# A change to a kernel

A Trainium2 kernel in raw Bass. Each change is traced through the code before it is run; then its result is given, and at the end why.

## The inputs

The reference program's inputs, by name, type and shape:

~~~text
x: float32 [4, 512, 512]
ctx_2048: float32 [4, 64, 512]
mask_BxS2_bk0: bool [4, 64]
L0_attn_Wq: float32 [2048, 512]
L0_attn_Wk: float32 [512, 512]
L0_attn_Wv: float32 [512, 512]
L0_attn_Wo: float32 [512, 2048]
L0_ffn_router_weight: float32 [8, 512]
L0_ffn_router_bias: float32 [8]
L0_ffn_gate_up_proj: float32 [8, 512, 1024]
L0_ffn_gate_up_proj_bias: float32 [8, 1024]
L0_ffn_down_proj: float32 [8, 512, 512]
L0_ffn_down_proj_bias: float32 [8, 512]
~~~

## The kernel

This version passes the check below. Parts that the changes do not touch are left out, as marked.

~~~python
from contextlib import ExitStack
import numpy as np
import concourse.bass as bass
from concourse import mybir
F32 = mybir.dt.float32
F32R = mybir.dt.float32r
U32 = mybir.dt.uint32
U8 = mybir.dt.uint8
ALU = mybir.AluOpType
ACT = mybir.ActivationFunctionType
AX = mybir.AxisListType
P = 128
B, L, D = 4, 512, 512
T = B * L
TT = T // P
DC = D // P
HQ, HKV, HD = 32, 8, 64
G = HQ // HKV
QB = L // P
MEM = 64
E, I = 8, 512
IB = I // P
EPS = 1e-5
NEG = -3.0e38
MASKED = -1e30
ALPHA, LIMIT = 1.702, 7.0
GROUPS = HKV
HEADS = B * G
PASSES = ((0, 0), (0, 1), (1, 0))
P_AT = [0, P, 3 * P, 6 * P]
P_LEN = 10 * P
PT_ZERO = 4 * P
PT_AT = [0, 5 * P, 9 * P, 8 * P]
PT_LEN = 12 * P
UNITS = [[(0, 0), (0, 1), (0, 2), (0, 3)], [(1, 1), (1, 2), (1, 3), (3, 3)], [(2, 2), (2, 3)]]
UNIT_PT = [0, PT_AT[1], PT_AT[2]]
def wait(eng, sem, value):
    if isinstance(value, int) and value <= 0:
        return
    eng.wait_ge(sem, value)
def ln_stats(nc, dve, s, pre, t, src, stats, mv, var_eps):
    k = t % 2
    nc.vector.bn_stats(stats[:, k, :], src).then_inc(s[pre + "stat_done"], 1)
    dve.wait_ge(s[pre + "stat_done"], t + 1)
    wait(dve, s[pre + "norm_done"], t - 1)
    nc.vector.bn_aggr(mv[:, k, :], stats[:, k, :]).then_inc(s[pre + "aggr_done"], 1)
    dve.wait_ge(s[pre + "aggr_done"], t + 1)
    nc.vector.tensor_scalar(var_eps[:, k:k + 1], mv[:, k, 1:2], EPS, None, ALU.add).then_inc(s[pre + "eps_done"], 1)
def ln_rstd(nc, pool, s, pre, t, var_eps, half, rstd):
    k = t % 2
    pool.wait_ge(s[pre + "eps_done"], t + 1)
    nc.gpsimd.tensor_tensor(rstd[:, k:k + 1], var_eps[:, k:k + 1], half[:, :], ALU.pow).then_inc(s[pre + "rstd_done"], 1)
def ln_norm(nc, dve, s, pre, t, src, dst, mv, rstd):
    k = t % 2
    dve.wait_ge(s[pre + "rstd_done"], t + 1)
    nc.vector.tensor_scalar(dst, src, mv[:, k, 0:1], rstd[:, k:k + 1], ALU.subtract, ALU.mult).then_inc(s[pre + "norm_done"], 1)
def decoder_layer(nc, x, ctx, mem_mask, wq, wk, wv, wo, router_w, router_b, gu_w, gu_b, down_w, down_b,
                  cos_t, sin_t, causal_t, ident_t, iota_t, out):
    stack = ExitStack()
    with stack:
        def sb(name, shape, dt=F32):
            return stack.enter_context(nc.sbuf_tensor(name, shape, dt))
        def sem(name):
            return stack.enter_context(nc.semaphore(name))
        x_res = sb("x_res", [P, TT, D])
        xn = [sb("xn_hi", [P, DC, T], F32R), sb("xn_lo", [P, DC, T], F32R)]
        ident = sb("ident", [P, P])
        stats = sb("stats", [P, 2, 6])
        mv = sb("mv", [P, 2, 2])
        var_eps = sb("var_eps", [P, 2])
        half = sb("half", [P, 1])
        rstd = sb("rstd", [P, 2])
        bank = [stack.enter_context(nc.psum_tensor(f"bank{i}", [P, 512], F32)) for i in range(8)]
# ... lines 74 to 76 left out
        def sa(name, shape, dt=F32):
            return attn.enter_context(nc.sbuf_tensor(name, shape, dt))
# ... lines 79 to 101 left out
        ln_out = probs
        S_BANK, T_BANK, O_BANK, PJ_BANK, WO_BANK = bank[0:3], bank[3:5], bank[5], bank[6], bank[7]
# ... lines 104 to 110 left out
        def settled(eng):
            eng.nop(nofuse=True)
# ... lines 113 to 243 left out
        def act_split(dst, src, sem_):
            nc.scalar.activation(dst, src, ACT.Copy).then_inc(sem_, 1)
# ... lines 246 to 329 left out
        def dve_lo(dst, src, hi, sem_):
            nc.vector.tensor_tensor(dst, src, hi.bitcast(F32), ALU.subtract).then_inc(sem_, 1)
# ... lines 332 to 466 left out
        with nc.Block() as block:
# ... lines 468 to 535 left out
            def _(dve):
# ... lines 537 to 543 left out
                for t in range(TT + 1):
# ... lines 545 to 547 left out
                    if t >= 1:
                        wait(dve, s["lnt_done"], t - 2)
                        ln_norm(nc, dve, s, "", t - 1, x_res[:, t - 1, :], ln_out[:, (t - 1) % 2, 0:D], mv, rstd)
# ... lines 551 to 574 left out
            def _(pool):
                nc.gpsimd.memset(half[:, :], -0.5).then_inc(s["half_done"], 1)
                pool.wait_ge(s["half_done"], 1)
                for t in range(TT):
                    ln_rstd(nc, pool, s, "", t, var_eps, half, rstd)
# ... lines 580 to 593 left out
        def st(name, shape, dt=F32):
            return stack.enter_context(nc.sbuf_tensor(name, shape, dt))
        ctx_raw = st("ctx_raw", [P, B, D])
        ctx_hi = st("ctx_hi", [P, B, D], F32R)
        ctx_lo = st("ctx_lo", [P, B, D], F32R)
        ctx_t = st("ctx_t", [P, B, DC, MEM])
        mask_u8 = st("mask_u8", [P, B * MEM], U8)
        mask_f = st("mask_f", [P, B, MEM])
        mask_scale = st("mask_scale", [P, B, MEM])
        mask_add = st("mask_add", [P, B, MEM])
        valid = st("valid", [P, B])
        ln_t = st("ln_t", [P, 2, D])
        ln_h = st("ln_h", [P, 2, D])
        xt = st("xt", [P, DC, P])
        mv_h = st("mv_h", [P, 2, 2])
        var_eps_h = st("var_eps_h", [P, 2])
        rstd_h = st("rstd_h", [P, 2])
        stats_h = st("stats_h", [P, 2, 6])
        m_sc = st("m_sc", [P, MEM])
        m_neg = st("m_neg", [P, 3])
        m_inv = st("m_inv", [P, 2])
        a_st = st("a_st", [P, P], F32R)
        rw_raw = st("rw_raw", [E, D])
        rw_t = st("rw_t", [P, DC, 2 * E], F32R)
        rb = st("rb", [P, E])
        iota = st("iota", [P, E])
        logits = st("logits", [P, 2, E])
        top = st("top", [P, 8])
        top_at = st("top_at", [P, 8], U32)
        top_f = st("top_f", [P, 2])
        gate2 = st("gate2", [P, 6])
        pick = st("pick", [P, 2, E])
        share = st("share", [P, TT, E])
# ... lines 627 to 629 left out
        gu_raw = st("gu_raw", [P, 2, DC, 2 * P])
# ... lines 631 to 634 left out
        bias = st("bias", [P, 2, 2])
# ... lines 636 to 640 left out
        for pre in ("m_", "h_"):
            names2 += [pre + e for e in ("stat_done", "aggr_done", "eps_done", "rstd_done", "norm_done")]
        names2 += ["mem_in", "mask_in", "rw_in", "small_in", "bd_in", "ctx_hi_done", "ctx_lo_done", "ctx_tr", "ctx_t_done",
# ... lines 644 to 647 left out
                   "share_e_done",
# ... lines 649 to 651 left out
        UNITS_E = E * IB
        STEPS = IB * B
        def pe_setup2(pe):
            pe.wait_ge(z["mem_in"], 32)
            for b in range(B):
                for c in range(DC):
                    last = nc.tensor.transpose(bank[b % 2][:, 2 * P * (b // 2) + c * MEM:2 * P * (b // 2) + (c + 1) * MEM],
                                               ctx_raw[0:MEM, b, c * P:(c + 1) * P], ident[0:MEM, 0:MEM])
            last.then_inc(z["ctx_tr"], 1)
            pe.wait_ge(z["rw_in"], 16)
            for c in range(DC):
                last = nc.tensor.transpose(bank[2][:, c * E:(c + 1) * E], rw_raw[:, c * P:(c + 1) * P], ident[0:E, 0:E])
            last.then_inc(z["rw_tr"], 1)
        M_TR, M_SC, A_TR, A_OUT, H_TR, H_LOG, S_TR, S_OUT = bank
        def pe_a(pe, t):
            b = t // QB
            pe.wait_ge(z["m_norm_done"], t + 1)
            wait(pe, z["mt_done"], t)
            for c in range(DC):
                last = nc.tensor.transpose(M_TR[:, c * P:(c + 1) * P], ln_t[:, t % 2, c * P:(c + 1) * P], ident[:, :])
            last.then_inc(z["mt_tr"], 1)
            pe.wait_ge(z["mt_done"], t + 1)
            wait(pe, z["m1"], t)
            for c in range(DC):
                last = nc.tensor.matmul(M_SC[:, 0:MEM], xt[:, c, :], ctx_t[:, b, c, :], start=(c == 0), stop=(c == DC - 1))
            last.then_inc(z["msc_done"], 1)
        def pe_b(pe, t):
            b = t // QB
            pe.wait_ge(z["mexp_done"], t + 1)
            wait(pe, z["at_lo"], t)
            nc.tensor.transpose(A_TR[0:MEM, 0:P], m_sc[:, :], ident[:, :]).then_inc(z["at_tr"], 1)
            pe.wait_ge(z["at_lo"], t + 1)
            wait(pe, z["x_mem"], t)
            nc.tensor.matmul(A_OUT[:, :], a_st[:, :], ctx_hi[:, b, :], start=True, stop=False)
            nc.tensor.matmul(A_OUT[:, :], a_st[:, :], ctx_lo[:, b, :], start=False, stop=True).then_inc(z["read_done"], 1)
        def pe_c(pe, t):
            pe.wait_ge(z["h_norm_done"], t + 1)
            wait(pe, z["ht_lo"], t)
            for c in range(DC):
                last = nc.tensor.transpose(H_TR[:, c * P:(c + 1) * P], ln_h[:, t % 2, c * P:(c + 1) * P], ident[:, :])
            last.then_inc(z["ht_tr"], 1)
            pe.wait_ge(z["ht_lo"], t + 1)
            wait(pe, z["l2"], t)
            for a in range(2):
                for c in range(DC):
                    last = nc.tensor.matmul(H_LOG[:, 0:2 * E], xn[a][:, c, t * P:(t + 1) * P], rw_t[:, c, :],
                                            start=(a == 0 and c == 0), stop=(a == 1 and c == DC - 1))
            last.then_inc(z["log_done"], 1)
        def pe_d(pe, t):
            pe.wait_ge(z["share_done"], t + 1)
            wait(pe, z["st_done"], t)
            nc.tensor.transpose(S_TR[0:E, 0:P], share[:, t, :], ident[:, :]).then_inc(z["st_tr"], 1)
            pe.wait_ge(z["st_done"], t + 1)
            wait(pe, z["x_bias"], t)
            nc.tensor.matmul(S_OUT[:, :], share_t[:, :], down_bias[:, :], start=True, stop=True).then_inc(z["bias_mm"], 1)
        def act_a(act, t):
            act.wait_ge(z["mt_tr"], t + 1)
            wait(act, z["msc_done"], t)
            nc.scalar.activation(xt[:, :, :], M_TR[:, :].rearrange("p (c n) -> p c n", c=DC), ACT.Copy).then_inc(z["mt_done"], 1)
        def act_b(act, t):
            act.wait_ge(z["m3"], t + 1)
            nc.scalar.activation(m_sc[:, :], m_sc[:, :], ACT.Exp, bias=m_neg[:, 1:2], accum_out=m_neg[:, 2:3]).then_inc(z["mexp_done"], 1)
            act.wait_ge(z["at_tr"], t + 1)
            wait(act, z["read_done"], t)
            act_split(a_st[0:MEM, :], A_TR[0:MEM, 0:P], z["at_hi"])
        def act_c(act, t):
            act.wait_ge(z["ht_tr"], t + 1)
            act_split(xn[0][:, :, t * P:(t + 1) * P], H_TR[:, :].rearrange("p (c n) -> p c n", c=DC), z["ht_hi"])
            act.wait_ge(z["diff_done"], t + 1)
            nc.scalar.activation(gate2[:, 1:2], gate2[:, 0:1], ACT.Exp).then_inc(z["gexp_done"], 1)
        def act_d(act, t):
            act.wait_ge(z["st_tr"], t + 1)
            wait(act, z["bias_mm"], t)
            nc.scalar.activation(share_t[:, :], S_TR[0:E, 0:P], ACT.Copy).then_inc(z["st_done"], 1)
        def dve_b1(dve, t):
            b = t // QB
            dve.wait_ge(z["msc_done"], t + 1)
            wait(dve, z["at_tr"], t)
            nc.vector.tensor_tensor(m_sc[:, :], M_SC[:, 0:MEM], mask_scale[:, b, :], ALU.mult).then_inc(z["m1"], 1)
            dve.wait_ge(z["m1"], t + 1)
            nc.vector.tensor_tensor_reduce(out=m_sc[:, :], in0=m_sc[:, :], in1=mask_add[:, b, :], scale=1.0, scalar=NEG,
                                           op0=ALU.add, op1=ALU.max, accum_out=m_neg[:, 0:1]).then_inc(z["m2"], 1)
            dve.wait_ge(z["m2"], t + 1)
            nc.vector.tensor_scalar(m_neg[:, 1:2], m_neg[:, 0:1], -1.0, None, ALU.mult).then_inc(z["m3"], 1)
        def dve_b2(dve, t):
            b = t // QB
            dve.wait_ge(z["mexp_done"], t + 1)
            nc.vector.reciprocal(m_inv[:, 0:1], m_neg[:, 2:3]).then_inc(z["msum_inv"], 1)
            dve.wait_ge(z["msum_inv"], t + 1)
            nc.vector.tensor_tensor(m_inv[:, 1:2], m_inv[:, 0:1], valid[:, b:b + 1], ALU.mult).then_inc(z["m_inv_done"], 1)
            dve.wait_ge(z["at_hi"], t + 1)
            nc.vector.tensor_tensor(a_st[MEM:P, :], A_TR[0:MEM, 0:P], a_st[0:MEM, :].bitcast(F32), ALU.subtract).then_inc(z["at_lo"], 1)
        def dve_b3(dve, t):
            dve.wait_ge(z["read_done"], t + 1)
            dve.wait_ge(z["m_inv_done"], t + 1)
            nc.vector.scalar_tensor_tensor(out=x_res[:, t, :], in0=A_OUT[:, :], scalar=m_inv[:, 1:2], in1=x_res[:, t, :],
                                           op0=ALU.mult, op1=ALU.add).then_inc(z["x_mem"], 1)
        def dve_c1(dve, t):
            dve.wait_ge(z["ht_hi"], t + 1)
            dve_lo(xn[1][:, :, t * P:(t + 1) * P], H_TR[:, :].rearrange("p (c n) -> p c n", c=DC), xn[0][:, :, t * P:(t + 1) * P], z["ht_lo"])
        def dve_c2(dve, t):
            dve.wait_ge(z["log_done"], t + 1)
            nc.vector.tensor_tensor(logits[:, 0, :], H_LOG[:, 0:E], rb[:, :], ALU.add).then_inc(z["l1"], 1)
            dve.wait_ge(z["l1"], t + 1)
            nc.vector.tensor_tensor(logits[:, 1, :], H_LOG[:, E:2 * E], logits[:, 0, :], ALU.add).then_inc(z["l2"], 1)
            dve.wait_ge(z["l2"], t + 1)
            nc.vector.max(top[:, :], logits[:, 1, :]).then_inc(z["top_done"], 1)
            dve.wait_ge(z["top_done"], t + 1)
            nc.vector.tensor_tensor(gate2[:, 0:1], top[:, 1:2], top[:, 0:1], ALU.subtract).then_inc(z["diff_done"], 1)
            nc.vector.max_index(top_at[:, :], top[:, :], logits[:, 1, :]).then_inc(z["topi_done"], 1)
            dve.wait_ge(z["topi_done"], t + 1)
            nc.vector.tensor_copy(top_f[:, :], top_at[:, 0:2]).then_inc(z["topf_done"], 1)
            dve.wait_ge(z["gexp_done"], t + 1)
            nc.vector.tensor_scalar(gate2[:, 2:3], gate2[:, 1:2], 1.0, None, ALU.add).then_inc(z["g1"], 1)
            dve.wait_ge(z["g1"], t + 1)
            nc.vector.reciprocal(gate2[:, 3:4], gate2[:, 2:3]).then_inc(z["g2"], 1)
            dve.wait_ge(z["g2"], t + 1)
            nc.vector.tensor_tensor(gate2[:, 4:5], gate2[:, 3:4], gate2[:, 1:2], ALU.mult).then_inc(z["g3"], 1)
            dve.wait_ge(z["topf_done"], t + 1)
            dve.wait_ge(z["g3"], t + 1)
            for k in range(2):
                nc.vector.tensor_scalar(pick[:, k, :], iota[:, :], top_f[:, k:k + 1], gate2[:, 3 + k:4 + k], ALU.is_equal, ALU.mult).then_inc(z["p1"], 1)
            dve.wait_ge(z["p1"], 2 * t + 2)
            nc.vector.tensor_tensor(share[:, t, :], pick[:, 0, :], pick[:, 1, :], ALU.add).then_inc(z["share_done"], 1)
        def dve_d(dve, t):
            dve.wait_ge(z["bias_mm"], t + 1)
            nc.vector.tensor_tensor(x_res[:, t, :], S_OUT[:, :], x_res[:, t, :], ALU.add).then_inc(z["x_bias"], 1)
# ... lines 779 to 792 left out
        def act_weights(act, e, ib):
            k, u = ib % 2, IB * e + ib
            act.wait_ge(z[f"gu_in{k}"], raw_in(ib, e))
            wait(act, z["dn_mm"], 4 * B * (u - 1))
            act_split(gu[0][:, k, :, :, :].rearrange("p c s i -> p c i s"), gu_raw[:, k, :, :].rearrange("p c (i s) -> p c i s", s=2), z["gu_hi_done"])
            act_split(dn[0][:, k, :], dn_raw[:, k, :], z["dn_hi_done"])
        def pool_weights(pool, e, ib):
            k, u = ib % 2, IB * e + ib
            pool.wait_ge(z[f"gu_in{k}"], raw_in(ib, e))
            pool.wait_ge(z["gu_hi_done"], u + 1)
            nc.gpsimd.tensor_tensor(gu[1][:, k, :, :, :].rearrange("p c s i -> p c i s"), gu_raw[:, k, :, :].rearrange("p c (i s) -> p c i s", s=2),
                                    gu[0][:, k, :, :, :].rearrange("p c s i -> p c i s").bitcast(F32), ALU.subtract).then_inc(z["gu_lo_done"], 1)
            pool.wait_ge(z["dn_hi_done"], u + 1)
            nc.gpsimd.tensor_tensor(dn[1][:, k, :], dn_raw[:, k, :], dn[0][:, k, :].bitcast(F32), ALU.subtract).then_inc(z["dn_lo_done"], 1)
# ... lines 807 to 874 left out
        def pe_expert(pe, e, final):
            for st_ in range(STEPS):
                if st_ + 1 < STEPS:
                    pe_gu(pe, e, st_ + 1)
                elif not final:
                    pe_gu(pe, e + 1, 0)
                pe_dn(pe, e, st_)
        def act_expert(act, e, final):
            for st_ in range(STEPS):
                if st_ + 1 < STEPS:
                    act_step(act, e, st_ + 1)
                elif not final:
                    act_step(act, e + 1, 0)
                if st_ % B == 1 and not (final and st_ // B == IB - 1):
                    act_weights(act, *next_unit(e, st_ // B))
        def dve_expert(dve, e, final):
            wait(dve, z["x_moe"], QB * STEPS * e)
            nc.vector.tensor_copy(share_e[:, :, :], share_of(e)).then_inc(z["share_e_done"], 1)
# ... lines 893 to 910 left out
        def pool_expert(pool, e, final):
            for ib in range(IB):
                if not (final and ib == IB - 1):
                    pool_weights(pool, *next_unit(e, ib))
        with nc.Block() as block:
            @block.sync
            def _(sp):
# ... lines 918 to 930 left out
                for b in range(B):
                    sp.wait_ge(z["x_moe"], QB * (E * STEPS - B + b + 1))
                    sp.dma_start(outr[:, b * QB:(b + 1) * QB, :], x_res[:, b * QB:(b + 1) * QB, :]).then_inc(z["out_done"], 16)
                sp.wait_ge(z["out_done"], 16 * B)
            @block.tensor
            def _(pe):
                pe_setup2(pe)
                pe.wait_ge(z["ctx_t_done"], 2)
                pe.wait_ge(z["ctx_lo_done"], 1)
                pe.wait_ge(z["rw_lo_done"], 1)
                pe.wait_ge(z["bd_in"], 16)
                for t in range(TT + 3):
                    if t < TT:
                        pe_a(pe, t)
                    if 1 <= t < TT + 1:
                        pe_b(pe, t - 1)
                    if 2 <= t < TT + 2:
                        pe_c(pe, t - 2)
                    if t >= 3:
                        pe_d(pe, t - 3)
                pe.wait_ge(z["x_bias"], TT)
                pe_gu(pe, 0, 0)
                pe_expert(pe, 0, False)
                with pe.Fori(1, E - 1) as e:
                    pe_expert(pe, e, False)
                pe_expert(pe, E - 1, True)
            @block.scalar
            def _(act):
                act.wait_ge(z["mem_in"], 32)
                act_split(ctx_hi[:, :, :], ctx_raw[:, :, :], z["ctx_hi_done"])
                act.wait_ge(z["ctx_tr"], 1)
                for k in range(2):
                    for half_ in range(2):
                        done = nc.scalar.activation(ctx_t[:, k + 2 * half_, :, :], bank[k][:, 2 * P * half_:2 * P * (half_ + 1)].rearrange("p (c m) -> p c m", c=DC), ACT.Copy)
                    done.then_inc(z["ctx_t_done"], 1)
                act.wait_ge(z["rw_tr"], 1)
                act_split(rw_t[:, :, 0:E], bank[2][:, 0:DC * E].rearrange("p (c e) -> p c e", c=DC), z["rw_hi_done"])
                for t in range(TT + 3):
                    if t < TT:
                        act_a(act, t)
                    if 1 <= t < TT + 1:
                        act_b(act, t - 1)
                    if 2 <= t < TT + 2:
                        act_c(act, t - 2)
                    if t >= 3:
                        act_d(act, t - 3)
                act_weights(act, 0, 0)
# ... lines 978 to 983 left out
            def _(dve):
                dve.wait_ge(z["mask_in"], 16)
                nc.vector.tensor_copy(mask_f[:, :, :], mask_u8[:, :].rearrange("p (b m) -> p b m", b=B)).then_inc(z["mask_f_done"], 1)
                dve.wait_ge(z["mask_f_done"], 1)
                nc.vector.tensor_scalar(mask_scale[:, :, :], mask_f[:, :, :], float(np.float32(1.0) / np.sqrt(np.float32(D))), None, ALU.mult).then_inc(z["mask_tab"], 1)
                nc.vector.tensor_scalar(mask_add[:, :, :], mask_f[:, :, :], -1.0, -MASKED, ALU.add, ALU.mult).then_inc(z["mask_tab"], 1)
                nc.vector.reduce_max(valid[:, :], mask_f[:, :, :], AX.X).then_inc(z["mask_tab"], 1)
                dve.wait_ge(z["ctx_hi_done"], 1)
                dve_lo(ctx_lo[:, :, :], ctx_raw[:, :, :], ctx_hi[:, :, :], z["ctx_lo_done"])
                dve.wait_ge(z["rw_hi_done"], 1)
                dve_lo(rw_t[:, :, E:2 * E], bank[2][:, 0:DC * E].rearrange("p (c e) -> p c e", c=DC), rw_t[:, :, 0:E], z["rw_lo_done"])
                dve.wait_ge(z["mask_tab"], 3)
                dve.wait_ge(z["small_in"], 32)
                for t in range(TT + 3):
                    a, b_, c_, d_ = t < TT, 1 <= t < TT + 1, 2 <= t < TT + 2, t >= 3
                    if a:
                        ln_stats(nc, dve, z, "m_", t, x_res[:, t, :], stats, mv, var_eps)
                    if c_:
                        ln_stats(nc, dve, z, "h_", t - 2, x_res[:, t - 2, :], stats_h, mv_h, var_eps_h)
                    if b_:
                        dve_b1(dve, t - 1)
                    if a:
                        wait(dve, z["mt_tr"], t - 1)
                        ln_norm(nc, dve, z, "m_", t, x_res[:, t, :], ln_t[:, t % 2, :], mv, rstd)
                    if c_:
                        wait(dve, z["ht_tr"], t - 3)
                        ln_norm(nc, dve, z, "h_", t - 2, x_res[:, t - 2, :], ln_h[:, t % 2, :], mv_h, rstd_h)
                    if b_:
                        dve_b2(dve, t - 1)
                    if c_:
                        dve_c1(dve, t - 2)
                    if b_:
                        dve_b3(dve, t - 1)
                        dve.wait_ge(z["x_mem"], t)
                    if c_:
                        dve_c2(dve, t - 2)
                    if d_:
                        dve_d(dve, t - 3)
                dve.wait_ge(z["share_done"], TT)
                dve_bias(dve, 0, 0)
                dve_gu(dve, 0, 0)
                dve_act(dve, 0, 0)
                dve_al(dve, 0, 0)
                dve_expert(dve, 0, False)
# ... lines 1028 to 1031 left out
            def _(pool):
                for t in range(TT + 2):
                    if t < TT:
                        ln_rstd(nc, pool, z, "m_", t, var_eps, half, rstd)
                    if t >= 2:
                        ln_rstd(nc, pool, z, "h_", t - 2, var_eps_h, half, rstd_h)
                pool_weights(pool, 0, 0)
                pool_expert(pool, 0, False)
                with pool.Fori(1, E - 1) as e:
                    pool_expert(pool, e, False)
                pool_expert(pool, E - 1, True)
_INS = ["x", "ctx_2048", "mask_BxS2_bk0", "L0_attn_Wq", "L0_attn_Wk", "L0_attn_Wv", "L0_attn_Wo",
# ... lines 1044 to 1053 left out
    iota = np.broadcast_to(np.arange(E, dtype=np.float32), (P, E)).copy()
    return {"cos": cos, "sin": sin, "causal": causal, "ident": np.eye(P, dtype=np.float32), "iota": iota}
def kernel(**inputs):
# ... lines 1057 to 1065 left out
    for name, a in arrays.items():
        args.append(nc.dram_tensor(name, a.shape, mybir.dt.from_np(a.dtype), kind="ExternalInput").ap())
    out = nc.dram_tensor("out", (B, L, D), F32, kind="ExternalOutput").ap()
# ... lines 1069 to 1072 left out
~~~

## The check

Each version is built for the chip and then run in the instruction-level simulator with its race detector on. The run must end, and the outputs must be finite and agree with the reference within bounds. A version can fail by a data race, a semaphore race, a deadlock, NaN or inf, wrong values, a read of memory that it has not written, or a refusal by the build. The simulator fills memory that was never written with NaN and refuses most reads of bytes that still belong to an earlier tile.

## Change 1, to the kernel above

~~~diff
--- before.py
+++ after.py
@@ -46,14 +46,12 @@
     nc.vector.bn_aggr(mv[:, k, :], stats[:, k, :]).then_inc(s[pre + "aggr_done"], 1)
     dve.wait_ge(s[pre + "aggr_done"], t + 1)
     nc.vector.tensor_scalar(var_eps[:, k:k + 1], mv[:, k, 1:2], EPS, None, ALU.add).then_inc(s[pre + "eps_done"], 1)
-def ln_rstd(nc, pool, s, pre, t, var_eps, half, rstd):
+def ln_norm(nc, pool, s, pre, t, src, dst, mv, var_eps, half, rstd):
     k = t % 2
     pool.wait_ge(s[pre + "eps_done"], t + 1)
     nc.gpsimd.tensor_tensor(rstd[:, k:k + 1], var_eps[:, k:k + 1], half[:, :], ALU.pow).then_inc(s[pre + "rstd_done"], 1)
-def ln_norm(nc, dve, s, pre, t, src, dst, mv, rstd):
-    k = t % 2
-    dve.wait_ge(s[pre + "rstd_done"], t + 1)
-    nc.vector.tensor_scalar(dst, src, mv[:, k, 0:1], rstd[:, k:k + 1], ALU.subtract, ALU.mult).then_inc(s[pre + "norm_done"], 1)
+    pool.wait_ge(s[pre + "rstd_done"], t + 1)
+    nc.gpsimd.tensor_scalar(dst, src, mv[:, k, 0:1], rstd[:, k:k + 1], ALU.subtract, ALU.mult).then_inc(s[pre + "norm_done"], 1)
 def decoder_layer(nc, x, ctx, mem_mask, wq, wk, wv, wo, router_w, router_b, gu_w, gu_b, down_w, down_b,
                   cos_t, sin_t, causal_t, ident_t, iota_t, out):
     stack = ExitStack()
@@ -545,9 +543,6 @@
                     if t < TT:
                         dve.wait_ge(s[f"x_in{t // QB}"], 16)
                         ln_stats(nc, dve, s, "", t, x_res[:, t, :], stats, mv, var_eps)
-                    if t >= 1:
-                        wait(dve, s["lnt_done"], t - 2)
-                        ln_norm(nc, dve, s, "", t - 1, x_res[:, t - 1, :], ln_out[:, (t - 1) % 2, 0:D], mv, rstd)
                     if t >= 3:
                         ln_lo(t - 3)
                     if t == 6:
@@ -576,7 +571,8 @@
                 nc.gpsimd.memset(half[:, :], -0.5).then_inc(s["half_done"], 1)
                 pool.wait_ge(s["half_done"], 1)
                 for t in range(TT):
-                    ln_rstd(nc, pool, s, "", t, var_eps, half, rstd)
+                    wait(pool, s["lnt_done"], t - 1)
+                    ln_norm(nc, pool, s, "", t, x_res[:, t, :], ln_out[:, t % 2, 0:D], mv, var_eps, half, rstd)
                 pool.wait_ge(s["const_in"], 48)
                 for r in range(3):
                     pool_rope(pool, 0, r, 0)
@@ -609,9 +605,9 @@
         var_eps_h = st("var_eps_h", [P, 2])
         rstd_h = st("rstd_h", [P, 2])
         stats_h = st("stats_h", [P, 2, 6])
-        m_sc = st("m_sc", [P, MEM])
-        m_neg = st("m_neg", [P, 3])
-        m_inv = st("m_inv", [P, 2])
+        m_sc = st("m_sc", [P, 2, MEM])
+        m_neg = st("m_neg", [P, 2, 3])
+        m_inv = st("m_inv", [P, 2, 2])
         a_st = st("a_st", [P, P], F32R)
         rw_raw = st("rw_raw", [E, D])
         rw_t = st("rw_t", [P, DC, 2 * E], F32R)
@@ -627,6 +623,7 @@
         share_e = st("share_e", [P, TT, 1])
         share_t = st("share_t", [E, P])
         down_bias = st("down_bias", [E, D])
+        bias_out = st("bias_out", [P, 2, D])
         gu_raw = st("gu_raw", [P, 2, DC, 2 * P])
         dn_raw = st("dn_raw", [P, 2, D])
         bias_raw = st("bias_raw", [P, 2, 2])
@@ -645,51 +642,58 @@
                    "mt_tr", "mt_done", "msc_done", "m1", "m2", "m3", "mexp_done", "msum_inv", "m_inv_done", "at_tr", "at_hi", "at_lo",
                    "read_done", "x_mem", "ht_tr", "ht_hi", "ht_lo", "log_done", "l1", "l2", "top_done", "topi_done", "diff_done",
                    "gexp_done", "g1", "g2", "g3", "topf_done", "p1", "share_done", "st_tr", "st_done", "bias_mm", "x_bias",
-                   "share_e_done",
+                   "share_e_done", "bias_out_done",
                    "gu_in0", "gu_in1", "gu_hi_done", "gu_lo_done", "dn_hi_done", "dn_lo_done", "bias_done", "gu_mm", "gate_done", "up_done",
                    "sig_done", "glu_done", "act_done", "ah_done", "al_done", "dn_mm", "x_moe", "out_done"]
         z = {name: sem("z_" + name) for name in names2}
         UNITS_E = E * IB
         STEPS = IB * B
-        def pe_setup2(pe):
+        M_TR, M_SC, A_TR, A_OUT, H_TR, H_LOG, S_TR, S_OUT = bank
+        def pe_setup(pe):
             pe.wait_ge(z["mem_in"], 32)
             for b in range(B):
                 for c in range(DC):
-                    last = nc.tensor.transpose(bank[b % 2][:, 2 * P * (b // 2) + c * MEM:2 * P * (b // 2) + (c + 1) * MEM],
-                                               ctx_raw[0:MEM, b, c * P:(c + 1) * P], ident[0:MEM, 0:MEM])
+                    at = 2 * P * (b // 2) + c * MEM
+                    last = nc.tensor.transpose((S_TR, S_OUT)[b % 2][:, at:at + MEM], ctx_raw[0:MEM, b, c * P:(c + 1) * P], ident[0:MEM, 0:MEM])
             last.then_inc(z["ctx_tr"], 1)
             pe.wait_ge(z["rw_in"], 16)
             for c in range(DC):
-                last = nc.tensor.transpose(bank[2][:, c * E:(c + 1) * E], rw_raw[:, c * P:(c + 1) * P], ident[0:E, 0:E])
+                last = nc.tensor.transpose(A_TR[:, c * E:(c + 1) * E], rw_raw[:, c * P:(c + 1) * P], ident[0:E, 0:E])
             last.then_inc(z["rw_tr"], 1)
-        M_TR, M_SC, A_TR, A_OUT, H_TR, H_LOG, S_TR, S_OUT = bank
-        def pe_a(pe, t):
-            b = t // QB
+        def pe_m_trans(pe, t):
             pe.wait_ge(z["m_norm_done"], t + 1)
             wait(pe, z["mt_done"], t)
             for c in range(DC):
                 last = nc.tensor.transpose(M_TR[:, c * P:(c + 1) * P], ln_t[:, t % 2, c * P:(c + 1) * P], ident[:, :])
             last.then_inc(z["mt_tr"], 1)
+        def pe_m_scores(pe, t):
+            if t == 0:
+                pe.wait_ge(z["ctx_t_done"], 2)
             pe.wait_ge(z["mt_done"], t + 1)
             wait(pe, z["m1"], t)
             for c in range(DC):
-                last = nc.tensor.matmul(M_SC[:, 0:MEM], xt[:, c, :], ctx_t[:, b, c, :], start=(c == 0), stop=(c == DC - 1))
+                last = nc.tensor.matmul(M_SC[:, 0:MEM], xt[:, c, :], ctx_t[:, t // QB, c, :], start=(c == 0), stop=(c == DC - 1))
             last.then_inc(z["msc_done"], 1)
-        def pe_b(pe, t):
-            b = t // QB
+        def pe_a_trans(pe, t):
+            if t == 0:
+                pe.wait_ge(z["rw_lo_done"], 1)
             pe.wait_ge(z["mexp_done"], t + 1)
             wait(pe, z["at_lo"], t)
-            nc.tensor.transpose(A_TR[0:MEM, 0:P], m_sc[:, :], ident[:, :]).then_inc(z["at_tr"], 1)
+            nc.tensor.transpose(A_TR[0:MEM, 0:P], m_sc[:, t % 2, :], ident[:, :]).then_inc(z["at_tr"], 1)
+        def pe_read(pe, t):
+            if t == 0:
+                pe.wait_ge(z["ctx_lo_done"], 1)
             pe.wait_ge(z["at_lo"], t + 1)
             wait(pe, z["x_mem"], t)
-            nc.tensor.matmul(A_OUT[:, :], a_st[:, :], ctx_hi[:, b, :], start=True, stop=False)
-            nc.tensor.matmul(A_OUT[:, :], a_st[:, :], ctx_lo[:, b, :], start=False, stop=True).then_inc(z["read_done"], 1)
-        def pe_c(pe, t):
+            nc.tensor.matmul(A_OUT[:, :], a_st[:, :], ctx_hi[:, t // QB, :], start=True, stop=False)
+            nc.tensor.matmul(A_OUT[:, :], a_st[:, :], ctx_lo[:, t // QB, :], start=False, stop=True).then_inc(z["read_done"], 1)
+        def pe_h_trans(pe, t):
             pe.wait_ge(z["h_norm_done"], t + 1)
             wait(pe, z["ht_lo"], t)
             for c in range(DC):
                 last = nc.tensor.transpose(H_TR[:, c * P:(c + 1) * P], ln_h[:, t % 2, c * P:(c + 1) * P], ident[:, :])
             last.then_inc(z["ht_tr"], 1)
+        def pe_logits(pe, t):
             pe.wait_ge(z["ht_lo"], t + 1)
             wait(pe, z["l2"], t)
             for a in range(2):
@@ -697,85 +701,117 @@
                     last = nc.tensor.matmul(H_LOG[:, 0:2 * E], xn[a][:, c, t * P:(t + 1) * P], rw_t[:, c, :],
                                             start=(a == 0 and c == 0), stop=(a == 1 and c == DC - 1))
             last.then_inc(z["log_done"], 1)
-        def pe_d(pe, t):
+        def pe_s_trans(pe, t):
+            if t == 0:
+                pe.wait_ge(z["ctx_t_done"], 2)
             pe.wait_ge(z["share_done"], t + 1)
             wait(pe, z["st_done"], t)
             nc.tensor.transpose(S_TR[0:E, 0:P], share[:, t, :], ident[:, :]).then_inc(z["st_tr"], 1)
+        def pe_bias(pe, t):
+            if t == 0:
+                pe.wait_ge(z["bd_in"], 16)
             pe.wait_ge(z["st_done"], t + 1)
-            wait(pe, z["x_bias"], t)
+            wait(pe, z["bias_out_done"], t)
             nc.tensor.matmul(S_OUT[:, :], share_t[:, :], down_bias[:, :], start=True, stop=True).then_inc(z["bias_mm"], 1)
-        def act_a(act, t):
+        def act_mt(act, t):
             act.wait_ge(z["mt_tr"], t + 1)
             wait(act, z["msc_done"], t)
             nc.scalar.activation(xt[:, :, :], M_TR[:, :].rearrange("p (c n) -> p c n", c=DC), ACT.Copy).then_inc(z["mt_done"], 1)
-        def act_b(act, t):
+        def act_m_exp(act, t):
             act.wait_ge(z["m3"], t + 1)
-            nc.scalar.activation(m_sc[:, :], m_sc[:, :], ACT.Exp, bias=m_neg[:, 1:2], accum_out=m_neg[:, 2:3]).then_inc(z["mexp_done"], 1)
+            k = t % 2
+            nc.scalar.activation(m_sc[:, k, :], m_sc[:, k, :], ACT.Exp, bias=m_neg[:, k, 1:2], accum_out=m_neg[:, k, 2:3]).then_inc(z["mexp_done"], 1)
+        def act_at(act, t):
             act.wait_ge(z["at_tr"], t + 1)
             wait(act, z["read_done"], t)
             act_split(a_st[0:MEM, :], A_TR[0:MEM, 0:P], z["at_hi"])
-        def act_c(act, t):
+        def act_ht(act, t):
             act.wait_ge(z["ht_tr"], t + 1)
             act_split(xn[0][:, :, t * P:(t + 1) * P], H_TR[:, :].rearrange("p (c n) -> p c n", c=DC), z["ht_hi"])
+        def act_gate_exp(act, t):
             act.wait_ge(z["diff_done"], t + 1)
             nc.scalar.activation(gate2[:, 1:2], gate2[:, 0:1], ACT.Exp).then_inc(z["gexp_done"], 1)
-        def act_d(act, t):
+        def act_share_t(act, t):
             act.wait_ge(z["st_tr"], t + 1)
             wait(act, z["bias_mm"], t)
             nc.scalar.activation(share_t[:, :], S_TR[0:E, 0:P], ACT.Copy).then_inc(z["st_done"], 1)
-        def dve_b1(dve, t):
-            b = t // QB
-            dve.wait_ge(z["msc_done"], t + 1)
-            wait(dve, z["at_tr"], t)
-            nc.vector.tensor_tensor(m_sc[:, :], M_SC[:, 0:MEM], mask_scale[:, b, :], ALU.mult).then_inc(z["m1"], 1)
-            dve.wait_ge(z["m1"], t + 1)
-            nc.vector.tensor_tensor_reduce(out=m_sc[:, :], in0=m_sc[:, :], in1=mask_add[:, b, :], scale=1.0, scalar=NEG,
-                                           op0=ALU.add, op1=ALU.max, accum_out=m_neg[:, 0:1]).then_inc(z["m2"], 1)
-            dve.wait_ge(z["m2"], t + 1)
-            nc.vector.tensor_scalar(m_neg[:, 1:2], m_neg[:, 0:1], -1.0, None, ALU.mult).then_inc(z["m3"], 1)
-        def dve_b2(dve, t):
-            b = t // QB
-            dve.wait_ge(z["mexp_done"], t + 1)
-            nc.vector.reciprocal(m_inv[:, 0:1], m_neg[:, 2:3]).then_inc(z["msum_inv"], 1)
-            dve.wait_ge(z["msum_inv"], t + 1)
-            nc.vector.tensor_tensor(m_inv[:, 1:2], m_inv[:, 0:1], valid[:, b:b + 1], ALU.mult).then_inc(z["m_inv_done"], 1)
+        def act_bias_out(act, t):
+            act.wait_ge(z["bias_mm"], t + 1)
+            wait(act, z["x_bias"], t - 1)
+            nc.scalar.activation(bias_out[:, t % 2, :], S_OUT[:, :], ACT.Copy).then_inc(z["bias_out_done"], 1)
+        def dve_scores_and_top(dve, tm, th):
+            m, h = tm is not None, th is not None
+            if h:
+                dve.wait_ge(z["log_done"], th + 1)
+                nc.vector.tensor_tensor(logits[:, 0, :], H_LOG[:, 0:E], rb[:, :], ALU.add).then_inc(z["l1"], 1)
+            if m:
+                b, k = tm // QB, tm % 2
+                dve.wait_ge(z["msc_done"], tm + 1)
+                wait(dve, z["at_tr"], tm - 1)
+                nc.vector.tensor_tensor(m_sc[:, k, :], M_SC[:, 0:MEM], mask_scale[:, b, :], ALU.mult).then_inc(z["m1"], 1)
+            if h:
+                dve.wait_ge(z["l1"], th + 1)
+                nc.vector.tensor_tensor(logits[:, 1, :], H_LOG[:, E:2 * E], logits[:, 0, :], ALU.add).then_inc(z["l2"], 1)
+            if m:
+                dve.wait_ge(z["m1"], tm + 1)
+                nc.vector.tensor_tensor_reduce(out=m_sc[:, k, :], in0=m_sc[:, k, :], in1=mask_add[:, b, :], scale=1.0, scalar=NEG,
+                                               op0=ALU.add, op1=ALU.max, accum_out=m_neg[:, k, 0:1]).then_inc(z["m2"], 1)
+            if h:
+                dve.wait_ge(z["l2"], th + 1)
+                nc.vector.max(top[:, :], logits[:, 1, :]).then_inc(z["top_done"], 1)
+            if m:
+                dve.wait_ge(z["m2"], tm + 1)
+                nc.vector.tensor_scalar(m_neg[:, k, 1:2], m_neg[:, k, 0:1], -1.0, None, ALU.mult).then_inc(z["m3"], 1)
+            if h:
+                dve.wait_ge(z["top_done"], th + 1)
+                nc.vector.tensor_tensor(gate2[:, 0:1], top[:, 1:2], top[:, 0:1], ALU.subtract).then_inc(z["diff_done"], 1)
+                nc.vector.max_index(top_at[:, :], top[:, :], logits[:, 1, :]).then_inc(z["topi_done"], 1)
+        def dve_sum_and_shares(dve, tm, th):
+            m, h = tm is not None, th is not None
+            k = (tm or 0) % 2
+            if h:
+                dve.wait_ge(z["topi_done"], th + 1)
+                nc.vector.tensor_copy(top_f[:, :], top_at[:, 0:2]).then_inc(z["topf_done"], 1)
+                dve.wait_ge(z["gexp_done"], th + 1)
+                nc.vector.tensor_scalar(gate2[:, 2:3], gate2[:, 1:2], 1.0, None, ALU.add).then_inc(z["g1"], 1)
+            if m:
+                dve.wait_ge(z["mexp_done"], tm + 1)
+                wait(dve, z["x_mem"], tm - 1)
+                nc.vector.reciprocal(m_inv[:, k, 0:1], m_neg[:, k, 2:3]).then_inc(z["msum_inv"], 1)
+            if h:
+                dve.wait_ge(z["g1"], th + 1)
+                nc.vector.reciprocal(gate2[:, 3:4], gate2[:, 2:3]).then_inc(z["g2"], 1)
+            if m:
+                dve.wait_ge(z["msum_inv"], tm + 1)
+                nc.vector.tensor_tensor(m_inv[:, k, 1:2], m_inv[:, k, 0:1], valid[:, tm // QB:tm // QB + 1], ALU.mult).then_inc(z["m_inv_done"], 1)
+            if h:
+                dve.wait_ge(z["g2"], th + 1)
+                nc.vector.tensor_tensor(gate2[:, 4:5], gate2[:, 3:4], gate2[:, 1:2], ALU.mult).then_inc(z["g3"], 1)
+                dve.wait_ge(z["topf_done"], th + 1)
+                dve.wait_ge(z["g3"], th + 1)
+                for j in range(2):
+                    nc.vector.tensor_scalar(pick[:, j, :], iota[:, :], top_f[:, j:j + 1], gate2[:, 3 + j:4 + j], ALU.is_equal, ALU.mult).then_inc(z["p1"], 1)
+                dve.wait_ge(z["p1"], 2 * th + 2)
+                nc.vector.tensor_tensor(share[:, th, :], pick[:, 0, :], pick[:, 1, :], ALU.add).then_inc(z["share_done"], 1)
+        def dve_at(dve, t):
             dve.wait_ge(z["at_hi"], t + 1)
             nc.vector.tensor_tensor(a_st[MEM:P, :], A_TR[0:MEM, 0:P], a_st[0:MEM, :].bitcast(F32), ALU.subtract).then_inc(z["at_lo"], 1)
-        def dve_b3(dve, t):
+        def dve_ht(dve, t):
+            dve.wait_ge(z["ht_hi"], t + 1)
+            dve_lo(xn[1][:, :, t * P:(t + 1) * P], H_TR[:, :].rearrange("p (c n) -> p c n", c=DC), xn[0][:, :, t * P:(t + 1) * P], z["ht_lo"])
+        def dve_x_mem(dve, t):
             dve.wait_ge(z["read_done"], t + 1)
             dve.wait_ge(z["m_inv_done"], t + 1)
-            nc.vector.scalar_tensor_tensor(out=x_res[:, t, :], in0=A_OUT[:, :], scalar=m_inv[:, 1:2], in1=x_res[:, t, :],
+            nc.vector.scalar_tensor_tensor(out=x_res[:, t, :], in0=A_OUT[:, :], scalar=m_inv[:, t % 2, 1:2], in1=x_res[:, t, :],
                                            op0=ALU.mult, op1=ALU.add).then_inc(z["x_mem"], 1)
-        def dve_c1(dve, t):
-            dve.wait_ge(z["ht_hi"], t + 1)
-            dve_lo(xn[1][:, :, t * P:(t + 1) * P], H_TR[:, :].rearrange("p (c n) -> p c n", c=DC), xn[0][:, :, t * P:(t + 1) * P], z["ht_lo"])
-        def dve_c2(dve, t):
-            dve.wait_ge(z["log_done"], t + 1)
-            nc.vector.tensor_tensor(logits[:, 0, :], H_LOG[:, 0:E], rb[:, :], ALU.add).then_inc(z["l1"], 1)
-            dve.wait_ge(z["l1"], t + 1)
-            nc.vector.tensor_tensor(logits[:, 1, :], H_LOG[:, E:2 * E], logits[:, 0, :], ALU.add).then_inc(z["l2"], 1)
-            dve.wait_ge(z["l2"], t + 1)
-            nc.vector.max(top[:, :], logits[:, 1, :]).then_inc(z["top_done"], 1)
-            dve.wait_ge(z["top_done"], t + 1)
-            nc.vector.tensor_tensor(gate2[:, 0:1], top[:, 1:2], top[:, 0:1], ALU.subtract).then_inc(z["diff_done"], 1)
-            nc.vector.max_index(top_at[:, :], top[:, :], logits[:, 1, :]).then_inc(z["topi_done"], 1)
-            dve.wait_ge(z["topi_done"], t + 1)
-            nc.vector.tensor_copy(top_f[:, :], top_at[:, 0:2]).then_inc(z["topf_done"], 1)
-            dve.wait_ge(z["gexp_done"], t + 1)
-            nc.vector.tensor_scalar(gate2[:, 2:3], gate2[:, 1:2], 1.0, None, ALU.add).then_inc(z["g1"], 1)
-            dve.wait_ge(z["g1"], t + 1)
-            nc.vector.reciprocal(gate2[:, 3:4], gate2[:, 2:3]).then_inc(z["g2"], 1)
-            dve.wait_ge(z["g2"], t + 1)
-            nc.vector.tensor_tensor(gate2[:, 4:5], gate2[:, 3:4], gate2[:, 1:2], ALU.mult).then_inc(z["g3"], 1)
-            dve.wait_ge(z["topf_done"], t + 1)
-            dve.wait_ge(z["g3"], t + 1)
-            for k in range(2):
-                nc.vector.tensor_scalar(pick[:, k, :], iota[:, :], top_f[:, k:k + 1], gate2[:, 3 + k:4 + k], ALU.is_equal, ALU.mult).then_inc(z["p1"], 1)
-            dve.wait_ge(z["p1"], 2 * t + 2)
-            nc.vector.tensor_tensor(share[:, t, :], pick[:, 0, :], pick[:, 1, :], ALU.add).then_inc(z["share_done"], 1)
-        def dve_d(dve, t):
-            dve.wait_ge(z["bias_mm"], t + 1)
-            nc.vector.tensor_tensor(x_res[:, t, :], S_OUT[:, :], x_res[:, t, :], ALU.add).then_inc(z["x_bias"], 1)
+        def pool_bias(pool, t):
+            pool.wait_ge(z["bias_out_done"], t + 1)
+            nc.gpsimd.tensor_tensor(x_res[:, t, :], bias_out[:, t % 2, :], x_res[:, t, :], ALU.add).then_inc(z["x_bias"], 1)
+        M_AT, EXP_AT, READ_AT, ADD_AT, H_AT, TOP_AT, S_AT, B_AT = range(1, 9)
+        ROUNDS = TT + B_AT
+        def on(step, k, t_of):
+            if 0 <= k - t_of < TT:
+                step(k - t_of)
         def sp_weights(sp, e, ib):
             k, u = ib % 2, IB * e + ib
             wait(sp, z["gu_lo_done"], u - 1)
@@ -934,47 +970,49 @@
                 sp.wait_ge(z["out_done"], 16 * B)
             @block.tensor
             def _(pe):
-                pe_setup2(pe)
-                pe.wait_ge(z["ctx_t_done"], 2)
-                pe.wait_ge(z["ctx_lo_done"], 1)
-                pe.wait_ge(z["rw_lo_done"], 1)
-                pe.wait_ge(z["bd_in"], 16)
-                for t in range(TT + 3):
-                    if t < TT:
-                        pe_a(pe, t)
-                    if 1 <= t < TT + 1:
-                        pe_b(pe, t - 1)
-                    if 2 <= t < TT + 2:
-                        pe_c(pe, t - 2)
-                    if t >= 3:
-                        pe_d(pe, t - 3)
-                pe.wait_ge(z["x_bias"], TT)
-                pe_gu(pe, 0, 0)
+                for k in range(ROUNDS):
+                    on(lambda t: pe_m_trans(pe, t), k, M_AT)
+                    if k == M_AT:
+                        pe_setup(pe)
+                    on(lambda t: pe_a_trans(pe, t), k, READ_AT)
+                    on(lambda t: pe_h_trans(pe, t), k, H_AT)
+                    on(lambda t: pe_s_trans(pe, t), k, S_AT)
+                    on(lambda t: pe_m_scores(pe, t), k, M_AT)
+                    on(lambda t: pe_read(pe, t), k, READ_AT)
+                    if k == TT + READ_AT:
+                        pe.wait_ge(z["mt_done"], TT)
+                        pe.wait_ge(z["m1"], TT)
+                        pe_gu(pe, 0, 0)
+                    on(lambda t: pe_logits(pe, t), k, H_AT)
+                    on(lambda t: pe_bias(pe, t), k, S_AT)
+                pe.wait_ge(z["x_mem"], TT)
+                pe.wait_ge(z["l2"], TT)
+                pe.wait_ge(z["bias_out_done"], TT)
                 pe_expert(pe, 0, False)
                 with pe.Fori(1, E - 1) as e:
                     pe_expert(pe, e, False)
                 pe_expert(pe, E - 1, True)
             @block.scalar
             def _(act):
-                act.wait_ge(z["mem_in"], 32)
-                act_split(ctx_hi[:, :, :], ctx_raw[:, :, :], z["ctx_hi_done"])
-                act.wait_ge(z["ctx_tr"], 1)
-                for k in range(2):
-                    for half_ in range(2):
-                        done = nc.scalar.activation(ctx_t[:, k + 2 * half_, :, :], bank[k][:, 2 * P * half_:2 * P * (half_ + 1)].rearrange("p (c m) -> p c m", c=DC), ACT.Copy)
-                    done.then_inc(z["ctx_t_done"], 1)
-                act.wait_ge(z["rw_tr"], 1)
-                act_split(rw_t[:, :, 0:E], bank[2][:, 0:DC * E].rearrange("p (c e) -> p c e", c=DC), z["rw_hi_done"])
-                for t in range(TT + 3):
-                    if t < TT:
-                        act_a(act, t)
-                    if 1 <= t < TT + 1:
-                        act_b(act, t - 1)
-                    if 2 <= t < TT + 2:
-                        act_c(act, t - 2)
-                    if t >= 3:
-                        act_d(act, t - 3)
-                act_weights(act, 0, 0)
+                for k in range(ROUNDS + 1):
+                    on(lambda t: act_bias_out(act, t), k, B_AT)
+                    on(lambda t: act_mt(act, t), k, M_AT)
+                    if k == M_AT:
+                        act.wait_ge(z["ctx_tr"], 1)
+                        for j in range(2):
+                            for half_ in range(2):
+                                done = nc.scalar.activation(ctx_t[:, j + 2 * half_, :, :], (S_TR, S_OUT)[j][:, 2 * P * half_:2 * P * (half_ + 1)].rearrange("p (c m) -> p c m", c=DC), ACT.Copy)
+                            done.then_inc(z["ctx_t_done"], 1)
+                        act.wait_ge(z["rw_tr"], 1)
+                        act_split(rw_t[:, :, 0:E], A_TR[:, 0:DC * E].rearrange("p (c e) -> p c e", c=DC), z["rw_hi_done"])
+                        act_split(ctx_hi[:, :, :], ctx_raw[:, :, :], z["ctx_hi_done"])
+                    on(lambda t: act_at(act, t), k, READ_AT)
+                    on(lambda t: act_ht(act, t), k, H_AT)
+                    on(lambda t: act_m_exp(act, t), k, EXP_AT)
+                    on(lambda t: act_gate_exp(act, t), k, TOP_AT)
+                    on(lambda t: act_share_t(act, t), k, S_AT)
+                    if k == TT:
+                        act_weights(act, 0, 0)
                 act_step(act, 0, 0)
                 act_expert(act, 0, False)
                 with act.Fori(1, E - 1) as e:
@@ -982,60 +1020,55 @@
                 act_expert(act, E - 1, True)
             @block.vector
             def _(dve):
-                dve.wait_ge(z["mask_in"], 16)
-                nc.vector.tensor_copy(mask_f[:, :, :], mask_u8[:, :].rearrange("p (b m) -> p b m", b=B)).then_inc(z["mask_f_done"], 1)
-                dve.wait_ge(z["mask_f_done"], 1)
-                nc.vector.tensor_scalar(mask_scale[:, :, :], mask_f[:, :, :], float(np.float32(1.0) / np.sqrt(np.float32(D))), None, ALU.mult).then_inc(z["mask_tab"], 1)
-                nc.vector.tensor_scalar(mask_add[:, :, :], mask_f[:, :, :], -1.0, -MASKED, ALU.add, ALU.mult).then_inc(z["mask_tab"], 1)
-                nc.vector.reduce_max(valid[:, :], mask_f[:, :, :], AX.X).then_inc(z["mask_tab"], 1)
-                dve.wait_ge(z["ctx_hi_done"], 1)
-                dve_lo(ctx_lo[:, :, :], ctx_raw[:, :, :], ctx_hi[:, :, :], z["ctx_lo_done"])
-                dve.wait_ge(z["rw_hi_done"], 1)
-                dve_lo(rw_t[:, :, E:2 * E], bank[2][:, 0:DC * E].rearrange("p (c e) -> p c e", c=DC), rw_t[:, :, 0:E], z["rw_lo_done"])
-                dve.wait_ge(z["mask_tab"], 3)
-                dve.wait_ge(z["small_in"], 32)
-                for t in range(TT + 3):
-                    a, b_, c_, d_ = t < TT, 1 <= t < TT + 1, 2 <= t < TT + 2, t >= 3
-                    if a:
-                        ln_stats(nc, dve, z, "m_", t, x_res[:, t, :], stats, mv, var_eps)
-                    if c_:
-                        ln_stats(nc, dve, z, "h_", t - 2, x_res[:, t - 2, :], stats_h, mv_h, var_eps_h)
-                    if b_:
-                        dve_b1(dve, t - 1)
-                    if a:
-                        wait(dve, z["mt_tr"], t - 1)
-                        ln_norm(nc, dve, z, "m_", t, x_res[:, t, :], ln_t[:, t % 2, :], mv, rstd)
-                    if c_:
-                        wait(dve, z["ht_tr"], t - 3)
-                        ln_norm(nc, dve, z, "h_", t - 2, x_res[:, t - 2, :], ln_h[:, t % 2, :], mv_h, rstd_h)
-                    if b_:
-                        dve_b2(dve, t - 1)
-                    if c_:
-                        dve_c1(dve, t - 2)
-                    if b_:
-                        dve_b3(dve, t - 1)
-                        dve.wait_ge(z["x_mem"], t)
-                    if c_:
-                        dve_c2(dve, t - 2)
-                    if d_:
-                        dve_d(dve, t - 3)
+                def tile_in(k, t_of):
+                    return k - t_of if 0 <= k - t_of < TT else None
+                for k in range(ROUNDS):
+                    dve_scores_and_top(dve, tile_in(k, EXP_AT), tile_in(k, TOP_AT))
+                    if k < TT:
+                        ln_stats(nc, dve, z, "m_", k, x_res[:, k, :], stats, mv, var_eps)
+                    if k == M_AT:
+                        dve.wait_ge(z["mask_in"], 16)
+                        nc.vector.tensor_copy(mask_f[:, :, :], mask_u8[:, :].rearrange("p (b m) -> p b m", b=B)).then_inc(z["mask_f_done"], 1)
+                        dve.wait_ge(z["mask_f_done"], 1)
+                        nc.vector.tensor_scalar(mask_scale[:, :, :], mask_f[:, :, :], float(np.float32(1.0) / np.sqrt(np.float32(D))), None, ALU.mult).then_inc(z["mask_tab"], 1)
+                        nc.vector.tensor_scalar(mask_add[:, :, :], mask_f[:, :, :], -1.0, -MASKED, ALU.add, ALU.mult).then_inc(z["mask_tab"], 1)
+                        nc.vector.reduce_max(valid[:, :], mask_f[:, :, :], AX.X).then_inc(z["mask_tab"], 1)
+                        dve.wait_ge(z["rw_hi_done"], 1)
+                        dve_lo(rw_t[:, :, E:2 * E], A_TR[:, 0:DC * E].rearrange("p (c e) -> p c e", c=DC), rw_t[:, :, 0:E], z["rw_lo_done"])
+                        dve.wait_ge(z["ctx_hi_done"], 1)
+                        dve_lo(ctx_lo[:, :, :], ctx_raw[:, :, :], ctx_hi[:, :, :], z["ctx_lo_done"])
+                        dve.wait_ge(z["mask_tab"], 3)
+                        dve.wait_ge(z["small_in"], 32)
+                    on(lambda t: dve_x_mem(dve, t), k, ADD_AT)
+                    if 0 <= k - ADD_AT < TT:
+                        dve.wait_ge(z["x_mem"], k - ADD_AT + 1)
+                        ln_stats(nc, dve, z, "h_", k - ADD_AT, x_res[:, k - ADD_AT, :], stats_h, mv_h, var_eps_h)
+                    on(lambda t: dve_at(dve, t), k, READ_AT)
+                    on(lambda t: dve_ht(dve, t), k, H_AT)
+                    dve_sum_and_shares(dve, tile_in(k, EXP_AT), tile_in(k, TOP_AT))
                 dve.wait_ge(z["share_done"], TT)
                 dve_bias(dve, 0, 0)
                 dve_gu(dve, 0, 0)
                 dve_act(dve, 0, 0)
                 dve_al(dve, 0, 0)
+                dve.wait_ge(z["x_bias"], TT)
                 dve_expert(dve, 0, False)
                 with dve.Fori(1, E - 1) as e:
                     dve_expert(dve, e, False)
                 dve_expert(dve, E - 1, True)
             @block.gpsimd
             def _(pool):
-                for t in range(TT + 2):
-                    if t < TT:
-                        ln_rstd(nc, pool, z, "m_", t, var_eps, half, rstd)
-                    if t >= 2:
-                        ln_rstd(nc, pool, z, "h_", t - 2, var_eps_h, half, rstd_h)
-                pool_weights(pool, 0, 0)
+                for k in range(ROUNDS + 1):
+                    if k < TT:
+                        wait(pool, z["mt_tr"], k - 1)
+                        ln_norm(nc, pool, z, "m_", k, x_res[:, k, :], ln_t[:, k % 2, :], mv, var_eps, half, rstd)
+                    t = k - ADD_AT
+                    if 0 <= t < TT:
+                        wait(pool, z["ht_tr"], t - 1)
+                        ln_norm(nc, pool, z, "h_", t, x_res[:, t, :], ln_h[:, t % 2, :], mv_h, var_eps_h, half, rstd_h)
+                    on(lambda t: pool_bias(pool, t), k, B_AT)
+                    if k == TT:
+                        pool_weights(pool, 0, 0)
                 pool_expert(pool, 0, False)
                 with pool.Fori(1, E - 1) as e:
                     pool_expert(pool, e, False)
~~~

### Trace

1. Hunks, in order.
 - `ln_rstd` and `ln_norm` merge into one Pool `ln_norm`, using `eps_done`, `rstd_done`, `norm_done`, `rstd`, `ln_out`.
 - The attention DVE loop loses `wait(dve, s["lnt_done"], t - 2)` and its `ln_norm`. The Pool loop gains `wait(pool, s["lnt_done"], t - 1)` and the new call.
 - `m_sc`, `m_neg`, `m_inv` get two slots. `bias_out` [P,2,D] and semaphore `bias_out_done` are new.
 - The PE helpers are split. Setup transposes of context move to `S_TR` and `S_OUT`, `bank[2]` for the router rows is now named `A_TR`, and some setup waits move inside `t == 0` tests.
 - The ACT helpers are split and `act_bias_out` is new. On DVE, scores are interleaved with top-2. `pool_bias` takes over the add into `x_res`.
 - Offsets `M_AT`..`B_AT` = 1..8, `ROUNDS` = 24. All four engine loops are rewritten. `pe_gu(pe, 0, 0)` moves to PE round 19, and the first weight splits move to round 16 of ACT and Pool.

2. Attention norm. For t=0, 1 no slot wait bites. At t=5 Pool waits `lnt_done` ≥ 4, so tiles 0..3 are transposed and slot 1 (tile 3) is free. The old code at loop t=6 waited 4 for the same tile. Can Pool read `x_res[:, t, :]` before its DMA? DVE waits `x_in`, then raises `stat_done`, `aggr_done`, `eps_done` through its own waits, and Pool waits `eps_done` ≥ t+1. Covered.

3. Slots of `mv`, `var_eps`, `rstd`. `bn_aggr` of t=5 waits `norm_done` ≥ 4, so tile 3's norm has finished with slot 1, and its pow finished earlier. The next `rstd[:, 1]` write on Pool follows `eps_done` ≥ 6, which implies that same wait. The Trainium skill's GPSIMD page warns that consecutive Pool instructions do not order the cores against each other. The read of `rstd` is nevertheless guarded by `pool.wait_ge(s[pre + "rstd_done"], t + 1)`. All operands are SBUF, so Pool may take them. Does DVE stall? `ln_stats(t)` needs norm t-2, hence transposes up to t-4, while `ln_lo(t-4)` was issued a round earlier. `pe_ln` and `ln_lo` are left out, but the printed part closes no cycle.

4. Space. `bias_out` adds 4096 bytes per partition and the small tiles 256+12+8. Printed tiles of this phase plus `x_res` (32768) and `xn` (65536), with `gu` and `dn` inferred from their use, come to about 183,400 bytes before the growth. The step buffers are left out, so the total cannot be formed.

5. Setup, round 1. PE does `pe_m_trans(0)`, then transposes context into `S_TR`/`S_OUT` and router rows into `A_TR`. ACT runs `act_mt(0)`, then waits `ctx_tr` and `rw_tr`. Has the loss of `act.wait_ge(z["mem_in"], 32)` exposed `ctx_raw`? PE raises `ctx_tr` only after `mem_in` ≥ 32, and ACT's `ctx_hi` split comes after `ctx_tr`. DVE reads `A_TR` after `rw_hi_done`, so ACT and DVE do not share that bank at once. Bank reuse: the first `pe_a_trans` waits `rw_lo_done`, which frees `A_TR`; the first `pe_s_trans` waits `ctx_t_done` ≥ 2, which frees both S banks. `ctx_t` is awaited in `pe_m_scores(0)`, `ctx_lo` (and by DVE's wait `ctx_hi`) in `pe_read(0)`, and `down_bias` by `bd_in` in `pe_bias(0)`. DVE waits `mask_tab` 3 and `small_in` 32 in round 1, before scores of tile 0 in round 2.

6. Cycle question, middle round k=10.
 - PE's early part: `m_trans(9)` needs Pool round 9; `a_trans(7)` needs `mexp_done` 8 (ACT round 9) and `at_lo` 7 (DVE round 9); `h_trans(5)` needs Pool's norm of 5 in round 9; `s_trans(3)` needs share 3 from DVE round 9. All belong to earlier rounds.
 - DVE start: scores of tile 8 and logits of tile 4 come from PE round 9; `at_tr` ≥ 7 (tile 6) also from PE round 9.
 - ACT: `bias_out(2)` needs `bias_mm` 3 from PE round 9; `mt(9)`, `at(7)`, `ht(5)` need PE's early part; `m_exp(8)` and `gate_exp(4)` need DVE's start.
 - DVE's rest: `x_mem(6)` needs `read_done` 7 from round 9; `at(7)` and `ht(5)` need ACT; the shares need the two exps, whose DVE inputs were issued first.
 - PE's late part: `m_scores(9)` needs `mt_done` 10 and `m1` 9; `read(7)` needs `at_lo` 8 and `x_mem` 7; `logits(5)` needs `ht_lo` 6 and `l2` 5; `bias(3)` needs `st_done` 4 and `bias_out_done` 3. These are all round 10 actions that do not need PE's late part.
 - Pool: norms need `eps_done` of DVE round 10 and `mt_tr` 9, `ht_tr` 5 of PE round 9.
 The dependency order is acyclic.

7. Double-buffered softmax. Tile 8 writes `m_sc` slot 0 after `at_tr` ≥ 7, so tile 6 was transposed. `m_neg` slot 0: ACT's bias read of tile 6 ended by `mexp_done`, which DVE awaited in round 8; the sum was read by the reciprocal, whose `msum_inv` was awaited. `m_inv` slot 0: `wait(dve, z["x_mem"], tm - 1)` with tm=8 gives 7, so `x_mem(6)`, issued earlier in round 10, has read it. No stale slot.

8. Gate tiles stay single. `gate2[:, 0:1]` of tile 5 is rewritten in round 11, after DVE awaited `gexp_done` for tile 4. ACT rewrites `gate2[:, 1:2]` only after the next `diff_done`, which follows `g3` and `p1` waits. `top` and `top_at` are read out before `topf_done` and `gexp_done`, both awaited. `pick` is rewritten without a wait on `share_done` for the preceding share add. Could the add read new values? Both are DVE instructions, and the vector page says the next operation does not start until the pipe empties; what orders this write after a read is DVE's own wait for the next tile's `l1`, which a DVE instruction issued after the add raises. It closes there.

9. `x_res`. `x_mem(t)` follows the m-norm through transpose, scores and read. The h statistics wait `x_mem` ≥ t+1. `pool_bias(t)` needs `bias_out_done`, which follows h-norm through logits and share. `bias_out` slot: ACT waits `x_bias` ≥ t-1, so tile t-2 was consumed. `S_OUT`: PE waits `bias_out_done` ≥ t. DVE waits `x_bias` ≥ 16 before `dve_expert`.

10. Tail. The last tile 15: `read` in round 18, `logits` in 20, `s_trans` and `bias` in 22, `act_bias_out` and `pool_bias` in 23; every range includes these. Round 19 exists, so `pe_gu(0,0)` is issued once, after `mt_done` 16 and `m1` 16, which empty `M_TR` and `M_SC`. Its weights come from ACT and Pool round 16, neither of which needs PE round 19: the `dn_mm` wait is for a negative value and `gu_in0` is SP's. Token data of the first batch were split by round 8 (`ht_lo` awaited by logits). `pe_gu` is left out; the two waits suggest that it writes banks 0 and 1, but no printed line shows it. Before `pe_expert`, `x_mem`, `l2` and `bias_out_done` at 16, with the `at_lo`, `ht_lo` and `st_done` waits already passed, clear the other six banks.

11. Weighing. No printed line gives a race, cycle or unwritten read. The riskiest new access is the early `pe_gu(pe, 0, 0)` beside live H and S banks, closed for banks 0 and 1 by `pe.wait_ge(z["m1"], TT)`. Next is Pool's write to `x_res`, closed by `dve.wait_ge(z["x_bias"], TT)`. What remains is the unseen banks of `pe_gu` and the unseen space total. The forecast is a pass.

Verdict before the run: it passes the check (chance of passing: 86 in 100).

### Result

The version passed the check.

## Why change 1 passed

A near version failed with a data race:

~~~text
PsumBankConflict: PSUM bank conflict (core 0): DVE READ(bank1) and the earlier PE WRITE(bank1) both use PSUM bank 1, partitions 0-31, and nothing orders them: the earlier instruction is PE instruction #5636 and engine DVE is only synchronized with PE instructions through #5628.
Prior Instruction I-8369 :  PE Matmult out=[dt.float32@bank1_set+64:[[512, 128], [1, 64]]] in=[dt.float32@ctx_t_set+192:[[1024, 128], [1, 64]], dt.float32@xt_set+384:[[512, 128], [1, 128]]] start_tensor_calc=False stop_tensor_calc=True tile_size=(128, 128) tile_position=(0, 0)  update:S[z_msc_done]++1
[cut]
~~~

From that version to this one (the hunks that bear on the fault; 2 others are left out):

~~~diff
--- before.py
+++ after.py
@@ -671,7 +671,7 @@
                 pe.wait_ge(z["ctx_t_done"], 2)
             pe.wait_ge(z["mt_done"], t + 1)
-            wait(pe, z["m1"], t - 1)
+            wait(pe, z["m1"], t)
             for c in range(DC):
-                last = nc.tensor.matmul(M_SC[:, (t % 2) * MEM:(t % 2 + 1) * MEM], xt[:, c, :], ctx_t[:, t // QB, c, :], start=(c == 0), stop=(c == DC - 1))
+                last = nc.tensor.matmul(M_SC[:, 0:MEM], xt[:, c, :], ctx_t[:, t // QB, c, :], start=(c == 0), stop=(c == DC - 1))
             last.then_inc(z["msc_done"], 1)
         def pe_a_trans(pe, t):
@@ -696,9 +696,8 @@
         def pe_logits(pe, t):
             pe.wait_ge(z["ht_lo"], t + 1)
-            wait(pe, z["l2"], t - 1)
-            at = (t % 2) * 2 * E
+            wait(pe, z["l2"], t)
             for a in range(2):
                 for c in range(DC):
-                    last = nc.tensor.matmul(H_LOG[:, at:at + 2 * E], xn[a][:, c, t * P:(t + 1) * P], rw_t[:, c, :],
+                    last = nc.tensor.matmul(H_LOG[:, 0:2 * E], xn[a][:, c, t * P:(t + 1) * P], rw_t[:, c, :],
                                             start=(a == 0 and c == 0), stop=(a == 1 and c == DC - 1))
             last.then_inc(z["log_done"], 1)
@@ -744,15 +743,14 @@
             m, h = tm is not None, th is not None
             if h:
-                at = (th % 2) * 2 * E
                 dve.wait_ge(z["log_done"], th + 1)
-                nc.vector.tensor_tensor(logits[:, 0, :], H_LOG[:, at:at + E], rb[:, :], ALU.add).then_inc(z["l1"], 1)
+                nc.vector.tensor_tensor(logits[:, 0, :], H_LOG[:, 0:E], rb[:, :], ALU.add).then_inc(z["l1"], 1)
             if m:
                 b, k = tm // QB, tm % 2
                 dve.wait_ge(z["msc_done"], tm + 1)
                 wait(dve, z["at_tr"], tm - 1)
-                nc.vector.tensor_tensor(m_sc[:, k, :], M_SC[:, k * MEM:(k + 1) * MEM], mask_scale[:, b, :], ALU.mult).then_inc(z["m1"], 1)
+                nc.vector.tensor_tensor(m_sc[:, k, :], M_SC[:, 0:MEM], mask_scale[:, b, :], ALU.mult).then_inc(z["m1"], 1)
             if h:
                 dve.wait_ge(z["l1"], th + 1)
-                nc.vector.tensor_tensor(logits[:, 1, :], H_LOG[:, at + E:at + 2 * E], logits[:, 0, :], ALU.add).then_inc(z["l2"], 1)
+                nc.vector.tensor_tensor(logits[:, 1, :], H_LOG[:, E:2 * E], logits[:, 0, :], ALU.add).then_inc(z["l2"], 1)
             if m:
                 dve.wait_ge(z["m1"], tm + 1)
~~~

The likeliest break was `M_SC`. PE reaches tile t's scores while DVE may still have tile t-1's to read, and both use bank 1. In `pe_m_scores`, `wait(pe, z["m1"], t)` holds the first write until DVE's read of tile t-1 has completed. `pe_logits` guards `H_LOG` the same way with `wait(pe, z["l2"], t)`.

The near version split the bank by `(t % 2) * MEM` and waited only `t - 1`, so PE could write one half while DVE read the other. The message shows it: a PE write at `bank1_set+64`, with context offset 192, is the last matmul of an odd tile of batch 0. From #5628 to #5636 are eight PE instructions, which fits four transposes and four matmuls, so likely tile 1 in round 2, against the read of tile 0. The DVE instruction is cut off.

The rule comes from the message and the Trainium skill's PSUM page: two engines conflict by bank and 32-partition quadrant, so separate columns do not help. That the H_LOG split would also fail is not run.

On a chip. No chip run of this version is shown, and a pass in the simulator leaves that open.

The trace in hindsight. The forecast was right. Step 6 carried the deciding wait, "`m1` 9", but only as a link in a cycle test. No step asked whether DVE and PE could meet in M_SC or H_LOG from one tile to the next (step 10 cleared them only for the tail); step 11 ranked the early `pe_gu` first.
Step 4: "about 183,400 bytes" recounts to 184,052 with the same inferred `gu` and `dn`, or 184,648 with `ident`, `stats`, `mv`, `var_eps`, `half` and `rstd` as well.
Step 8: "does not start until the pipe empties" omits what the same paragraph of the vector page adds: a next operation that is not held starts earlier.
The pass settles the doubt about space and, for the simulator only, the one about the banks of `pe_gu`. Steps 2, 3, 4 and 10 rested partly on left-out lines.

To carry over. When a pipeline is re-timed so that PE may write the next tile while DVE still reads the last from the same PSUM bank, check that PE waits for that read itself (`t`, not `t - 1`); splitting the bank by columns does not separate them.
